# A change to a kernel

A Trainium2 kernel in raw Bass. Each change is traced through the code before it is run; then its result is given, and at the end why.

## The kernel

This version passes the check below. Parts that the changes do not touch are left out, as marked.

~~~python
from contextlib import ExitStack
import concourse.bass as bass
from concourse import mybir
P = 128
F32 = mybir.dt.float32
I32 = mybir.dt.int32
ALU = mybir.AluOpType
ACT = mybir.ActivationFunctionType
AX_X = mybir.AxisListType.X
GROUP = 4
GROUPS = 4
RING = GROUP * GROUPS
MIN_SLOTS = 20
TOP = 8
DICE_EPS = 0.001
BN_EPS = 1e-05
CHUNK = 256
def recommender_kernel(nc, items, users, history, item_table, user_table, W1, b1, g1, be1, a1,
                       W2, b2, g2, be2, a2, W3, b3, out):
    B, HIST = history.shape
    N_ITEM, D = item_table.shape
    N_USER = user_table.shape[0]
    D_IN, D1 = W1.shape
    D2 = W2.shape[1]
    TILES = B // P
    KX, M1, M2 = D_IN // P, D1 // P, D2 // P
    spans = [(0, P), (P, P)] + [(b, CHUNK) for b in range(CHUNK, B, CHUNK)]
    N_SPANS = len(spans)
    NARROW = 2
    QUARTER = 4 * P
    Z_DVE = 3
    KEYS = -(-HIST // TOP) * TOP
    BINS = HIST + 1
    LAST = N_USER - 1
    SLOTS = TILES * HIST
    COLS = SLOTS + HIST + 2 * RING
    PAIRS = SLOTS // GROUP + TILES + 1
    assert D == P and D_IN == 3 * P and B % CHUNK == 0 and TILES * P == B
    assert KEYS <= D and CHUNK == 2 * P
    with ExitStack() as ctx:
        def sb(name, shape, dt=F32):
            return ctx.enter_context(nc.sbuf_tensor(name, shape, dt))
        def sem(name):
            return ctx.enter_context(nc.semaphore(name))
# ... lines 45 to 47 left out
        wide = sb("wide", [P, 4 * B])
        work = sb("work", [P, 3 * M1 * CHUNK])
        prep_room = h1.rearrange("p m b -> p (m b)")
        user_rows = prep_room[:, 0:B].rearrange("p (t d) -> p t d", d=D)
        item_rows = prep_room[:, B:2 * B].rearrange("p (t d) -> p t d", d=D)
        at = 2 * B
        n_idx = TILES * HIST
        hist_raw = prep_room[:, at:at + n_idx].bitcast(I32)
        hist_fix = prep_room[:, at + n_idx:at + 2 * n_idx]
        at += 2 * n_idx
        keys = prep_room[:, at:at + TILES * KEYS].rearrange("p (t k) -> p t k", k=KEYS)
        at += TILES * KEYS
        n_bins = BINS * TILES
        in_bin = prep_room[:, at:at + n_bins]
        upto = prep_room[:, at + n_bins:at + 2 * n_bins]
        goes_on = prep_room[:, at + 2 * n_bins:at + 3 * n_bins]
        at += 3 * n_bins
        hot_b = prep_room[:, at:at + TILES * P].rearrange("p (t b) -> p t b", b=P)
        assert at + TILES * P <= M1 * B
        USER, ITEM = KEYS, KEYS + D
        ROW = KEYS + 2 * D
        ranked = wide[:, 0:TILES * ROW].rearrange("p (t x) -> p t x", x=ROW)
        slot_no = wide[:, TILES * ROW:TILES * ROW + COLS]
        assert TILES * ROW + COLS <= 4 * B
        stream = work[:, 0:COLS].bitcast(I32)
# ... lines 73 to 81 left out
        ids_neg = sb("ids_neg", [P, 2 * TILES])
        ids_fix = sb("ids_fix", [P, 2 * TILES])
        ids = sb("ids", [P, 2 * TILES], I32)
        lasts = sb("lasts", [P, TILES])
        bin_no = sb("bin_no", [P, BINS])
        col_no = sb("col_no", [P, P])
        tile_floor = sb("tile_floor", [P, TILES + 1])
        user_no = sb("user_no", [P, TILES])
        not_before = sb("not_before", [P, P])
        first_only = sb("first_only", [P, P])
        bin_rows = sb("bin_rows", [P, BINS])
        bin_ends = sb("bin_ends", [P, BINS])
        bin_base = sb("bin_base", [P, BINS])
        rank = sb("rank", [P, TILES])
        reached = sb("reached", [P, TILES, TILES + 1])
        hot_a = sb("hot_a", [P, TILES, TILES])
        rank_a = sb("rank_a", [P, TILES])
        rank_b = sb("rank_b", [P, TILES])
        placed = sb("placed", [P, TILES, 2 * TILES])
        perm = sb("perm", [P, TILES], I32)
        ranked_lasts = sb("ranked_lasts", [P, TILES])
        left = sb("left", [P, TILES])
        slots = sb("slots", [P, TILES])
        ends_f = sb("ends_f", [P, TILES + 1])
        ends = sb("ends", [P, TILES + 1], I32)
# ... lines 107 to 121 left out
        mean_of1 = sb("mean_of1", [P, P])
        ones = sb("ones", [P, P])
        n_par = 3 * M1 + 4 * M2
# ... lines 125 to 144 left out
        var_eps = sb("var_eps", [P, 1])
# ... lines 146 to 159 left out
        by_user = nc.dram_tensor("by_user", [B, ROW], F32).ap()
        by_tile = by_user.rearrange("(t p) x -> p t x", p=P)
        ps = ctx.enter_context(nc.psum_tensor("ps", [P, 8, 512], F32))
        ids_ps = ps[:, 0, 0:2 * TILES]
        bins_ps = ps[:, 0, 64:64 + BINS]
        before_ps = ps[:, 1, 0:BINS]
        placed_ps = ps[:, 2, 0:2 * TILES]
        fewest_ps = ps[:, 3, 0:TILES]
        par_ps = ps[:, 7, 0:n_par]
        pooled_ps = ps[:, 1, 0:P]
        l1_ps = ps[:, 2:4, :].rearrange("p a (m b) -> p (a m) b", b=P)
        user_now = ps[:, 4, 0:D]
# ... lines 172 to 187 left out
        prep = sem("prep")
        ids_float = sem("ids_float")
        ids_ready = sem("ids_ready")
        rows_landed = [sem(f"rows_landed{i}") for i in range(4)]
        keys_fixed = sem("keys_fixed")
        by_user_kept = sem("by_user_kept")
        bins_counted = sem("bins_counted")
        bins_summed = sem("bins_summed")
        places_ready = sem("places_ready")
        placed_done = sem("placed_done")
        perm_ready = sem("perm_ready")
        lasts_ranked = sem("lasts_ranked")
        fewest_spread = sem("fewest_spread")
        plan_ready = sem("plan_ready")
        par_turned = sem("par_turned")
        par_ready = sem("par_ready")
        ranked_landed = [sem(f"ranked_landed{t}") for t in range(TILES)]
        slot_no_made = sem("slot_no_made")
        turned = sem("turned")
        both_kept = sem("both_kept")
# ... lines 208 to 213 left out
        user_set = sem("user_set")
# ... lines 215 to 270 left out
        N_CONSTS = 9
        def hold(eng, semaphore, value):
            if not isinstance(value, int):
                eng.wait_ge(semaphore, value)
                eng.sem_inc(passed, 1)
            elif value > 0:
                eng.wait_ge(semaphore, value)
        def end_of(eng, t):
            return eng.value_load(ends[0:1, t + 1:t + 2], min_val=MIN_SLOTS * (t + 1), max_val=HIST * (t + 1))
        def pipelined(step):
            for i in range(N_SPANS + 5):
                step(i, lambda lag, i=i: 0 <= i - lag < N_SPANS)
        def chunk(c):
            return slice(spans[c][0], spans[c][0] + spans[c][1])
        def tiles_of(c):
            return range(spans[c][0] // P, (spans[c][0] + spans[c][1]) // P)
        def dev_of(c):
            return dev[c % 3][:, 0:M1 * spans[c][1]]
        def by_block(flat, m):
            return flat.rearrange("p (m b) -> p m b", m=m)
        def stats_of(c):
            return () if c == 0 else (0, slice(0, CHUNK)) if c == 1 else (c - 1, chunk(c))
        def by_other(c):
            return range(3, M1) if c == 0 else range(M1 - 2, M1)
        def others(c):
            return sum(len(by_other(x)) for x in range(1, c + 1))
        block = ctx.enter_context(nc.Block())
        @block.sync
        def _(sp):
            sp.dma_start(ids_raw[0:TILES, :], users.rearrange("(t p) -> t p", p=P)).then_inc(ids_loaded, 16)
            sp.dma_start(ids_raw[TILES:2 * TILES, :], items.rearrange("(t p) -> t p", p=P)).then_inc(ids_loaded, 16)
            sp.dma_start(hist_raw.rearrange("p (t h) -> p t h", h=HIST),
                         history.rearrange("(t p) h -> p t h", p=P)).then_inc(hist_loaded, 16)
            sp.dma_start(last_row[:, :], user_table[LAST:LAST + 1, :].to_broadcast([P, D])).then_inc(last_loaded, 16)
            at = 0
            for v, m in ((b1, M1), (g1, M1), (be1, M1), (b2, M2), (g2, M2), (be2, M2)):
                sp.dma_start(par_rows[at:at + m, :], v.rearrange("(m p) -> m p", p=P)).then_inc(par_loaded, 16)
                at += m
            sp.dma_start(par_rows[at:at + M2, :], W3.rearrange("(m p) a -> m (p a)", p=P)).then_inc(par_loaded, 16)
            for i, a in enumerate((a1, a2)):
                sp.dma_start(alphas[:, i:i + 1], a.rearrange("(a b) -> a b", a=1).to_broadcast([P, 1])).then_inc(alphas_loaded, 16)
            sp.dma_start(bias3[:, :], b3.rearrange("(a b) -> a b", a=1).to_broadcast([P, 1])).then_inc(alphas_loaded, 16)
            sp.dma_start(w1[:, :, :], W1.rearrange("(k p) n -> p k n", p=P)).then_inc(w1_loaded, 16)
            sp.wait_ge(by_user_kept, 16 * 5)
            sp.dma_start(w2[:, :, :], W2.rearrange("(k p) n -> p k n", p=P)).then_inc(w2_loaded, 16)
        @block.gpsimd
        def _(pool):
            nc.gpsimd.memset(ident[:, :], 0.0).then_inc(consts_made, 1)
            pool.wait_ge(consts_made, 1)
            nc.gpsimd.affine_select(out=ident[:, :], in_=ident[:, :], compare_op=ALU.not_equal, fill=1.0,
                                    base=0, pattern=[[-1, P]], channel_multiplier=1).then_inc(consts_made, 1)
            nc.gpsimd.memset(ones[:, :], 1.0).then_inc(consts_made, 1)
            nc.gpsimd.iota(bin_no[:, :], [[1, BINS]], base=0, channel_multiplier=0,
                           allow_small_or_imprecise_dtypes=True).then_inc(consts_made, 1)
            pool.wait_ge(ids_ready, 1)
            for t in range(TILES):
                nc.gpsimd.indirect_dma_start(user_rows[:, t, :], None, user_table,
                                             bass.IndirectOffsetOnAxis(ids[:, t:t + 1], 0)).then_inc(rows_landed[t // 8], 16)
                if t == 0:
                    nc.gpsimd.memset(not_before[:, :], -1.0).then_inc(consts_made, 1)
                    nc.gpsimd.iota(col_no[:, :], [[1, P]], base=1, channel_multiplier=0,
                                   allow_small_or_imprecise_dtypes=True).then_inc(consts_made, 1)
                    nc.gpsimd.iota(tile_floor[:, :], [[P, TILES + 1]], base=1, channel_multiplier=0,
                                   allow_small_or_imprecise_dtypes=True).then_inc(consts_made, 1)
                    nc.gpsimd.iota(user_no[:, :], [[P, TILES]], base=0, channel_multiplier=1,
                                   allow_small_or_imprecise_dtypes=True).then_inc(consts_made, 1)
                    pool.wait_ge(consts_made, 8)
                    nc.gpsimd.affine_select(out=not_before[:, :], in_=not_before[:, :], compare_op=ALU.is_ge, fill=0.0,
                                            base=0, pattern=[[-1, P]], channel_multiplier=1).then_inc(consts_made, 1)
            for t in range(TILES):
                nc.gpsimd.indirect_dma_start(item_rows[:, t, :], None, item_table,
                                             bass.IndirectOffsetOnAxis(ids[:, TILES + t:TILES + t + 1], 0)).then_inc(rows_landed[2 + t // 8], 16)
            nc.gpsimd.memset(mean_of1[:, :], 1.0 / D1).then_inc(slot_no_made, 1)
            nc.gpsimd.memset(var_eps[:, :], D1 * DICE_EPS).then_inc(slot_no_made, 1)
            nc.gpsimd.iota(slot_no, [[1, COLS]], base=0, channel_multiplier=0,
                           allow_small_or_imprecise_dtypes=True).then_inc(slot_no_made, 1)
            pool.wait_ge(perm_ready, 1)
            pool.wait_ge(by_user_kept, 16 * 5)
            for t in range(TILES):
                nc.gpsimd.indirect_dma_start(ranked[:, t, :], None, by_user,
                                             bass.IndirectOffsetOnAxis(perm[:, t:t + 1], 0)).then_inc(ranked_landed[t], 16)
            pool.wait_ge(plan_ready, 1)
            rings = (end_of(pool, TILES - 1) >> 4) + 1
            assert RING == 16
            def gather(q, j):
                s = q * GROUP + j
                nc.gpsimd.indirect_dma_start(rows[:, s, :], None, user_table,
                                             bass.IndirectOffsetOnAxis(slot_idx[:, s:s + 1], 0)).then_inc(landed[s], 16)
            def relay(q, count):
                for j in range(GROUP):
                    pool.wait_ge(landed[q * GROUP + j], count)
                    pool.sem_inc(arrived if j == GROUP - 1 else passed, 1)
# ... lines 363 to 365 left out
                    gather(q, j)
                    if q and j == GROUP - 2:
                        relay(q - 1, 16)
            with pool.Fori(1, rings) as r:
                for q in range(GROUPS):
                    hold(pool, idx_ready, GROUPS * r + (q + 1))
                    hold(pool, rows_free, GROUPS * r + (q - GROUPS + 1))
# ... lines 373 to 381 left out
            def normalise(c):
                for k in by_other(c):
                    nc.gpsimd.tensor_scalar(h1[:, k, chunk(c)], h1[:, k, chunk(c)], scale1[:, k:k + 1],
                                            shift1[:, k:k + 1], ALU.mult, ALU.add).then_inc(normed_other, 1)
# ... lines 386 to 400 left out
        def _(dve):
# ... lines 402 to 414 left out
            dve.sem_inc(ids_ready, 1)
            nc.vector.memset(keys[:, :, HIST:KEYS], -float(LAST)).then_inc(prep, 1)
            nc.vector.memset(ends_f[:, 0:1], 0.0).then_inc(prep, 1)
            dve.wait_ge(hist_loaded, 16)
            nc.vector.tensor_scalar(hist_fix, hist_raw, 0.0, float(N_USER), ALU.is_lt, ALU.mult).then_inc(prep, 1)
            dve.wait_ge(prep, 8)
            nc.vector.tensor_tensor(hist_fix, hist_raw, hist_fix, ALU.add).then_inc(prep, 1)
            dve.wait_ge(prep, 9)
            nc.vector.tensor_scalar(hist_fix, hist_fix, -1.0, 0.0, ALU.mult, ALU.min).then_inc(prep, 1)
            dve.wait_ge(prep, 10)
            own = keys[:, :, 0:HIST]
            by_key = hist_fix.rearrange("p (t h) -> p t h", h=HIST)
            nc.vector.tensor_scalar(own, by_key, -float(LAST), None, ALU.max).then_inc(keys_fixed, 1)
            nc.vector.tensor_scalar(hist_fix, hist_fix, -float(LAST), None, ALU.is_le).then_inc(prep, 1)
            dve.wait_ge(prep, 11)
            nc.vector.tensor_reduce(lasts[:, :], by_key, AX_X, ALU.add).then_inc(prep, 1)
            dve.wait_ge(consts_made, N_CONSTS)
            dve.wait_ge(prep, 12)
            bins3 = in_bin.rearrange("p (c t) -> p c t", t=TILES)
            upto3 = upto.rearrange("p (c t) -> p c t", t=TILES)
            nc.vector.tensor_tensor(bins3, lasts[:, :].unsqueeze(1).to_broadcast([P, BINS, TILES]),
                                    bin_no[:, :].unsqueeze(2).to_broadcast([P, BINS, TILES]), ALU.is_equal).then_inc(prep, 1)
            dve.wait_ge(prep, 13)
            nc.vector.tensor_reduce(bin_rows[:, :], bins3, AX_X, ALU.add).then_inc(bins_counted, 1)
            nc.vector.memset(goes_on, 1.0).then_inc(prep, 1)
            dve.wait_ge(prep, 14)
            nc.vector.memset(goes_on.rearrange("p (c t) -> p c t", t=TILES)[:, :, 0:1], 0.0).then_inc(prep, 1)
            dve.wait_ge(bins_summed, 2)
            nc.vector.tensor_tensor_scan(bin_ends[:, :], ones[:, 0:BINS], bins_ps, 0.0, ALU.mult, ALU.add).then_inc(prep, 1)
            dve.wait_ge(prep, 16)
            nc.vector.tensor_tensor(bin_base[:, :], bin_ends[:, :], before_ps, ALU.add).then_inc(prep, 1)
            dve.wait_ge(prep, 17)
            first_t = bins3[:, :, 0]
            nc.vector.tensor_tensor(first_t, first_t, bin_base[:, :], ALU.add).then_inc(prep, 1)
            dve.wait_ge(prep, 18)
            nc.vector.tensor_tensor_scan(upto, goes_on, in_bin, 0.0, ALU.mult, ALU.add).then_inc(prep, 1)
            dve.wait_ge(prep, 19)
            nc.vector.tensor_tensor(first_t, first_t, bin_base[:, :], ALU.subtract).then_inc(prep, 1)
            dve.wait_ge(prep, 20)
            nc.vector.tensor_tensor(upto, upto, in_bin, ALU.mult).then_inc(prep, 1)
            dve.wait_ge(prep, 21)
            nc.vector.tensor_reduce(rank[:, :], upto3.rearrange("p c t -> p t c"), AX_X, ALU.add).then_inc(prep, 1)
            dve.wait_ge(prep, 22)
            nc.vector.tensor_tensor(reached[:, :, :], rank[:, :].unsqueeze(2).to_broadcast([P, TILES, TILES + 1]),
                                    tile_floor[:, :].unsqueeze(1).to_broadcast([P, TILES, TILES + 1]), ALU.is_ge).then_inc(prep, 1)
            dve.wait_ge(prep, 23)
            nc.vector.tensor_reduce(rank_a[:, :], reached[:, :, 1:TILES + 1], AX_X, ALU.add).then_inc(prep, 1)
            nc.vector.tensor_tensor(hot_a[:, :, :], reached[:, :, 0:TILES], reached[:, :, 1:TILES + 1], ALU.subtract).then_inc(prep, 1)
            dve.wait_ge(prep, 24)
            nc.vector.scalar_tensor_tensor(rank_b[:, :], rank_a[:, :], -float(P), rank[:, :], ALU.mult, ALU.add).then_inc(prep, 1)
            dve.wait_ge(prep, 25)
            nc.vector.tensor_tensor(placed[:, :, 0:TILES], hot_a[:, :, :],
                                    user_no[:, :].unsqueeze(2).to_broadcast([P, TILES, TILES]), ALU.mult).then_inc(prep, 1)
            nc.vector.tensor_tensor(placed[:, :, TILES:2 * TILES], hot_a[:, :, :],
                                    lasts[:, :].unsqueeze(2).to_broadcast([P, TILES, TILES]), ALU.mult).then_inc(prep, 1)
            dve.wait_ge(prep, 26)
            nc.vector.tensor_tensor(hot_b, rank_b[:, :].unsqueeze(2).to_broadcast([P, TILES, P]),
                                    col_no[:, :].unsqueeze(1).to_broadcast([P, TILES, P]), ALU.is_equal).then_inc(prep, 1)
            dve.wait_ge(prep, 29)
            dve.sem_inc(places_ready, 1)
            nc.vector.memset(first_only[:, :], 0.0).then_inc(prep, 1)
            dve.wait_ge(prep, 30)
            nc.vector.memset(first_only[0:1, :], 1.0).then_inc(prep, 1)
            nc.vector.memset(stream, 0).then_inc(prep, 1)
            dve.wait_ge(placed_done, 1)
            nc.vector.tensor_copy(perm[:, :], placed_ps[:, 0:TILES]).then_inc(perm_ready, 1)
            dve.wait_ge(prep, 31)
            nc.vector.tensor_copy(ranked_lasts[:, :], placed_ps[:, TILES:2 * TILES]).then_inc(lasts_ranked, 1)
            dve.wait_ge(fewest_spread, 1)
            nc.vector.tensor_scalar(left[:, :], fewest_ps, float(HIST - MIN_SLOTS), None, ALU.min).then_inc(prep, 1)
            dve.wait_ge(prep, 33)
            nc.vector.tensor_scalar(slots[:, :], left[:, :], -1.0, float(HIST), ALU.mult, ALU.add).then_inc(prep, 1)
            dve.wait_ge(prep, 34)
            nc.vector.tensor_tensor_scan(ends_f[:, 1:TILES + 1], ones[:, 0:TILES], slots[:, :], 0.0, ALU.mult, ALU.add).then_inc(prep, 1)
            dve.wait_ge(prep, 35)
            nc.vector.tensor_copy(ends[:, :], ends_f[:, :]).then_inc(prep, 1)
            dve.wait_ge(prep, 36)
            dve.sem_inc(plan_ready, 1)
            begin = [0]
            for t in range(TILES):
                begin.append(end_of(dve, t))
            def find_top(t, before):
                hold(dve, keys_cut, before)
                nc.vector.max(top[:, :], ranked[:, t, 0:KEYS]).then_inc(top_found, 1)
            def hand_top(col, before):
                hold(dve, top_found, before + 1)
                nc.vector.tensor_scalar(stream[:, bass.ds(col, TOP)], top[:, :], -1.0, None, ALU.mult).then_inc(sorted_out, 1)
            def cut_top(t, before):
                hold(dve, sorted_out, before + 1)
                of = ranked[:, t, 0:KEYS]
                nc.vector.match_replace(of, top[:, :], of, -float(LAST)).then_inc(keys_cut, 1)
            dve.wait_ge(ranked_landed[0], 16)
            for r in range(RING // TOP):
                find_top(0, r)
                hand_top(r * TOP, r)
                cut_top(0, r)
            nc.vector.tensor_copy(slot_idx[:, :], stream[:, 0:RING]).then_inc(idx_ready, GROUPS)
            first_rounds = (begin[1] + (2 * TOP - 1)) >> 3
            with dve.Fori(RING // TOP, first_rounds) as r:
                find_top(0, r)
                hand_top(r * TOP, r)
# ... lines 516 to 530 left out
            def layer1_stats(t):
                dve.wait_ge(l1_kept, M1 * (t + 1))
                for m in range(M1):
                    nc.vector.bn_stats(stats1[:, m, t, :], h1[:, m, t * P:(t + 1) * P]).then_inc(stats_done, 1)
# ... lines 535 to 553 left out
            for t in range(TILES):
                g0, g1 = begin[t] >> 2 if t else 0, begin[t + 1] >> 2
                assert GROUP == 4
                if t:
                    hold(dve, scored, g0 + t)
                else:
                    dve.wait_ge(ranked_landed[0], 16)
                nc.vector.tensor_copy(user_now, ranked[:, t, USER:USER + D]).then_inc(user_set, 1)
                dve.wait_ge(user_set, t + 1)
                nc.vector.tensor_tensor_reduce(last_prod[:, :], last_row[:, :], user_now, 1.0, 0.0,
# ... lines 564 to 566 left out
                    dve.wait_ge(last_ready, t)
                nc.vector.tensor_scalar(last_weight[:, :], last_score[:, :], left[:, t:t + 1], None,
                                        ALU.mult).then_inc(last_weighed, 1)
                if t + 1 < TILES:
                    dve.wait_ge(ranked_landed[t + 1], 16)
                with dve.Fori(0, g1 - g0) as r:
                    g = (dve.snap(r + g0) if t else r).with_bounds(max_val=HIST * (t + 1) // GROUP - 1)
# ... lines 574 to 716 left out
            def finish(t):
                dve.wait_ge(y_summed, t + 1)
                nc.vector.tensor_scalar(y_col[:, t:t + 1], y_sum[:, t:t + 1], rest2[:, 0:1], bias3[:, 0:1],
                                        ALU.mult, ALU.add).then_inc(y_kept, 1)
# ... lines 721 to 727 left out
            finish(TILES - 1)
        @block.scalar
        def _(act):
            act.wait_ge(keys_fixed, 1)
            act.wait_ge(prep, 7)
            act.dma_start(by_tile[:, :, 0:KEYS], keys).then_inc(by_user_kept, 16)
            for i in range(4):
                act.wait_ge(rows_landed[i], 16 * 8)
                of, x = ((user_rows, USER), (item_rows, ITEM))[i // 2]
                half = slice(8 * (i % 2), 8 * (i % 2) + 8)
                act.dma_start(by_tile[:, half, x:x + D], of[:, half, :]).then_inc(by_user_kept, 16)
            act.wait_ge(last_loaded, 16)
            act.wait_ge(par_ready, 2)
            act.wait_ge(slot_no_made, 3)
            for k in range(M2):
                nc.scalar.activation(w3_diag[:, k, :], ident[:, :], ACT.Copy, scale=w3c[:, k:k + 1]).then_inc(w3_spread, 1)
# ... lines 744 to 747 left out
            def keep_layer1(t, first):
                act.wait_ge(l1_done, 2 * t + first // 4 + 1)
                if t == TILES - 1:
                    act.wait_ge(stats_done, M1 * t + first + 4)
                for m in range(first, first + 4):
                    nc.scalar.activation(h1[:, m, t * P:(t + 1) * P], l1_ps[:, m, :], ACT.Identity,
                                         bias=b1c[:, m:m + 1]).then_inc(l1_kept, 1)
            def scale_rows(g, t, after):
                hold(act, scored, g + (t + 1))
                for j in range(GROUP):
                    hold(act, slot_summed, g * GROUP + (t * GROUP + j - GROUP + 1 + GROUP))
                    nc.scalar.activation(scaled[:, j, :], rows[:, bass.ds((g & (GROUPS - 1)) * GROUP + j, 1), :], ACT.Copy,
                                         scale=score[:, bass.ds(g * GROUP + (t * GROUP + j), 1)]).then_inc(
                                             slot_scaled if j < GROUP - 1 else after, 1)
# ... lines 762 to 785 left out
            def normalise(c):
                for k in range(M1):
                    if k not in by_other(c):
                        nc.scalar.activation(h1[:, k, chunk(c)], h1[:, k, chunk(c)], ACT.Identity,
                                             bias=shift1[:, k:k + 1], scale=scale1[:, k:k + 1]).then_inc(normed_act, 1)
# ... lines 791 to 838 left out
        def _(pe):
            pe.wait_ge(consts_made, 3)
            pe.wait_ge(ids_float, 1)
            nc.tensor.transpose(ids_ps, ids_f[:, :], ident[0:2 * TILES, 0:2 * TILES]).then_inc(ids_turned, 1)
            pe.wait_ge(par_loaded, 16 * 7)
            nc.tensor.transpose(par_ps, par_rows[:, :], ident[0:n_par, 0:n_par]).then_inc(par_turned, 1)
            pe.wait_ge(consts_made, N_CONSTS)
            pe.wait_ge(bins_counted, 1)
            pe.wait_ge(ids_ready, 1)
            nc.tensor.matmul(bins_ps, ones[:, :], bin_rows[:, :], start=True, stop=True).then_inc(bins_summed, 1)
            nc.tensor.matmul(before_ps, not_before[:, :], bin_rows[:, :], start=True, stop=True).then_inc(bins_summed, 1)
            pe.wait_ge(places_ready, 1)
            for t in range(TILES):
                mm = nc.tensor.matmul(placed_ps, hot_b[:, t, :], placed[:, t, :], start=(t == 0), stop=(t == TILES - 1))
            mm.then_inc(placed_done, 1)
            pe.wait_ge(lasts_ranked, 1)
            nc.tensor.matmul(fewest_ps, first_only[:, :], ranked_lasts[:, :], start=True, stop=True).then_inc(fewest_spread, 1)
            pe.wait_ge(w1_loaded, 16)
            pe.wait_ge(plan_ready, 1)
            begin = [0]
            for t in range(TILES):
# ... lines 860 to 877 left out
            def add_rows(g, t, end):
                for j in range(GROUP):
# ... lines 880 to 885 left out
                    nc.tensor.matmul(pooled_ps, scaled[:, j, :], ident[:, :], start=False, stop=False,
                                     skip_group_check=True).then_inc(slot_summed, 1)
            for t in range(TILES):
                g0, g1 = begin[t] >> 2 if t else 0, begin[t + 1] >> 2
                pe.wait_ge(ranked_landed[t], 16)
                if t:
                    pe.wait_ge(both_kept, t)
                nc.tensor.transpose(turn_ps[:, 0:P], ranked[:, t, USER:USER + D], ident[:, :])
                nc.tensor.transpose(turn_ps[:, P:2 * P], ranked[:, t, ITEM:ITEM + D], ident[:, :]).then_inc(turned, 1)
                pe.wait_ge(last_ready, t + 1)
                if t:
# ... lines 897 to 968 left out
            def turn(t):
                for k in range(M2):
                    mm = nc.tensor.transpose(turned_ps[t % 4][:, k * P:(k + 1) * P], h2[:, k, t * P:(t + 1) * P], ident[:, :])
                mm.then_inc(z_turned, 1)
            def weigh_turned(t):
                for k in range(M2):
                    mm = nc.tensor.matmul(weighted_ps[t % 4][:, k * P:(k + 1) * P], h2[:, k, t * P:(t + 1) * P], w3_diag[:, k, :],
                                          start=True, stop=True)
                mm.then_inc(z_weighted, 1)
# ... lines 978 to 997 left out
_INS = ['r_items', 'r_users', 'r_history_users', 'L0_rec_item_table', 'L0_rec_user_table', 'L0_rec_W1', 'L0_rec_b1',
        'L0_rec_g1', 'L0_rec_be1', 'L0_rec_a1', 'L0_rec_W2', 'L0_rec_b2', 'L0_rec_g2', 'L0_rec_be2', 'L0_rec_a2',
        'L0_rec_W3', 'L0_rec_b3']
_OUTS = [((2048, 1), 'float32')]
def kernel(**inputs):
# ... lines 1003 to 1008 left out
    for name in _INS:
        a = _np.ascontiguousarray(inputs[name])
        arrays[f"in_{name}_dram"] = a
        args.append(nc.dram_tensor(f"in_{name}_dram", a.shape, _mybir.dt.from_np(a.dtype), kind="ExternalInput").ap())
    for i, (shape, dtype) in enumerate(_OUTS):
        dt = _mybir.dt.from_np(_np.dtype(dtype))
        args.append(nc.dram_tensor(f"out_{i}_dram", shape, dt, kind="ExternalOutput").ap())
# ... lines 1016 to 1020 left out
~~~

## The check

Each version is built for the chip and then run in the instruction-level simulator with its race detector on. The run must end, and the outputs must be finite and agree with the reference within bounds. A version can fail by a data race, a semaphore race, a deadlock, NaN or inf, wrong values, a read of memory that it has not written, or a refusal by the build. The simulator fills memory that was never written with NaN and refuses most reads of bytes that still belong to an earlier tile.

## Change 1, to the kernel above

~~~diff
--- before.py
+++ after.py
@@ -48,24 +48,23 @@
         wide = sb("wide", [P, 4 * B])
         work = sb("work", [P, 3 * M1 * CHUNK])
         prep_room = h1.rearrange("p m b -> p (m b)")
-        user_rows = prep_room[:, 0:B].rearrange("p (t d) -> p t d", d=D)
-        item_rows = prep_room[:, B:2 * B].rearrange("p (t d) -> p t d", d=D)
-        at = 2 * B
+        USER, ITEM = KEYS, KEYS + D
+        ROW = KEYS + 2 * D
+        people = prep_room[:, 0:TILES * ROW].rearrange("p (t x) -> p t x", x=ROW)
+        keys = people[:, :, 0:KEYS]
+        at = TILES * ROW
         n_idx = TILES * HIST
         hist_raw = prep_room[:, at:at + n_idx].bitcast(I32)
         hist_fix = prep_room[:, at + n_idx:at + 2 * n_idx]
+        first_places = prep_room[:, at:at + TILES * P].rearrange("p (t b) -> p t b", b=P)
         at += 2 * n_idx
-        keys = prep_room[:, at:at + TILES * KEYS].rearrange("p (t k) -> p t k", k=KEYS)
-        at += TILES * KEYS
         n_bins = BINS * TILES
-        in_bin = prep_room[:, at:at + n_bins]
+        goes_on = prep_room[:, at:at + n_bins]
         upto = prep_room[:, at + n_bins:at + 2 * n_bins]
-        goes_on = prep_room[:, at + 2 * n_bins:at + 3 * n_bins]
-        at += 3 * n_bins
+        at += 2 * n_bins
         hot_b = prep_room[:, at:at + TILES * P].rearrange("p (t b) -> p t b", b=P)
-        assert at + TILES * P <= M1 * B
-        USER, ITEM = KEYS, KEYS + D
-        ROW = KEYS + 2 * D
+        second_places = prep_room[:, at + TILES * P:at + 2 * TILES * P].rearrange("p (t b) -> p t b", b=P)
+        assert at + 2 * TILES * P <= M1 * B and TILES * P <= 2 * n_idx
         ranked = wide[:, 0:TILES * ROW].rearrange("p (t x) -> p t x", x=ROW)
         slot_no = wide[:, TILES * ROW:TILES * ROW + COLS]
         assert TILES * ROW + COLS <= 4 * B
@@ -82,9 +81,8 @@
         ids_neg = sb("ids_neg", [P, 2 * TILES])
         ids_fix = sb("ids_fix", [P, 2 * TILES])
         ids = sb("ids", [P, 2 * TILES], I32)
-        lasts = sb("lasts", [P, TILES])
         bin_no = sb("bin_no", [P, BINS])
-        col_no = sb("col_no", [P, P])
+        col_no = sb("col_no", [P, 2 * P])
         tile_floor = sb("tile_floor", [P, TILES + 1])
         user_no = sb("user_no", [P, TILES])
         not_before = sb("not_before", [P, P])
@@ -92,11 +90,9 @@
         bin_rows = sb("bin_rows", [P, BINS])
         bin_ends = sb("bin_ends", [P, BINS])
         bin_base = sb("bin_base", [P, BINS])
-        rank = sb("rank", [P, TILES])
         reached = sb("reached", [P, TILES, TILES + 1])
         hot_a = sb("hot_a", [P, TILES, TILES])
         rank_a = sb("rank_a", [P, TILES])
-        rank_b = sb("rank_b", [P, TILES])
         placed = sb("placed", [P, TILES, 2 * TILES])
         perm = sb("perm", [P, TILES], I32)
         ranked_lasts = sb("ranked_lasts", [P, TILES])
@@ -163,9 +159,19 @@
         ids_ps = ps[:, 0, 0:2 * TILES]
         bins_ps = ps[:, 0, 64:64 + BINS]
         before_ps = ps[:, 1, 0:BINS]
+        lasts = ps[:, 1, P:P + TILES]
+        rank = ps[:, 1, P + TILES:P + 2 * TILES]
+        rank_b = ps[:, 1, P + 2 * TILES:P + 3 * TILES]
+        four_banks = ps[:, 3:7, :].rearrange("p a f -> p (a f)")
+        wrap = four_banks[:, 0:n_idx]
+        in_bin = four_banks[:, 0:n_bins]
+        first_keys_ps = ps[:, 6, 0:KEYS]
+        first_user_ps = ps[:, 5, 0:D]
+        first_item_ps = ps[:, 7, 0:D]
+        second_ps = ps[:, 6, 0:ROW]
         placed_ps = ps[:, 2, 0:2 * TILES]
         fewest_ps = ps[:, 3, 0:TILES]
-        par_ps = ps[:, 7, 0:n_par]
+        par_ps = ps[:, 0, 256:256 + n_par]
         pooled_ps = ps[:, 1, 0:P]
         l1_ps = ps[:, 2:4, :].rearrange("p a (m b) -> p (a m) b", b=P)
         user_now = ps[:, 4, 0:D]
@@ -193,6 +199,7 @@
         by_user_kept = sem("by_user_kept")
         bins_counted = sem("bins_counted")
         bins_summed = sem("bins_summed")
+        places_found = sem("places_found")
         places_ready = sem("places_ready")
         placed_done = sem("placed_done")
         perm_ready = sem("perm_ready")
@@ -201,6 +208,9 @@
         plan_ready = sem("plan_ready")
         par_turned = sem("par_turned")
         par_ready = sem("par_ready")
+        first_placed = sem("first_placed")
+        second_placed = sem("second_placed")
+        tile_kept = sem("tile_kept")
         ranked_landed = [sem(f"ranked_landed{t}") for t in range(TILES)]
         slot_no_made = sem("slot_no_made")
         turned = sem("turned")
@@ -311,6 +321,14 @@
                 sp.dma_start(alphas[:, i:i + 1], a.rearrange("(a b) -> a b", a=1).to_broadcast([P, 1])).then_inc(alphas_loaded, 16)
             sp.dma_start(bias3[:, :], b3.rearrange("(a b) -> a b", a=1).to_broadcast([P, 1])).then_inc(alphas_loaded, 16)
             sp.dma_start(w1[:, :, :], W1.rearrange("(k p) n -> p k n", p=P)).then_inc(w1_loaded, 16)
+            sp.wait_ge(keys_fixed, 1)
+            sp.wait_ge(prep, 7)
+            sp.dma_start(by_tile[:, :, 0:KEYS], keys).then_inc(by_user_kept, 16)
+            for i in range(4):
+                sp.wait_ge(rows_landed[i], 16 * 8)
+                x = (USER, ITEM)[i // 2]
+                half = slice(8 * (i % 2), 8 * (i % 2) + 8)
+                sp.dma_start(by_tile[:, half, x:x + D], people[:, half, x:x + D]).then_inc(by_user_kept, 16)
             sp.wait_ge(by_user_kept, 16 * 5)
             sp.dma_start(w2[:, :, :], W2.rearrange("(k p) n -> p k n", p=P)).then_inc(w2_loaded, 16)
         @block.gpsimd
@@ -322,13 +340,17 @@
             nc.gpsimd.memset(ones[:, :], 1.0).then_inc(consts_made, 1)
             nc.gpsimd.iota(bin_no[:, :], [[1, BINS]], base=0, channel_multiplier=0,
                            allow_small_or_imprecise_dtypes=True).then_inc(consts_made, 1)
+            nc.gpsimd.memset(mean_of1[:, :], 1.0 / D1).then_inc(slot_no_made, 1)
+            nc.gpsimd.memset(var_eps[:, :], D1 * DICE_EPS).then_inc(slot_no_made, 1)
+            nc.gpsimd.iota(slot_no, [[1, COLS]], base=0, channel_multiplier=0,
+                           allow_small_or_imprecise_dtypes=True).then_inc(slot_no_made, 1)
             pool.wait_ge(ids_ready, 1)
             for t in range(TILES):
-                nc.gpsimd.indirect_dma_start(user_rows[:, t, :], None, user_table,
+                nc.gpsimd.indirect_dma_start(people[:, t, USER:USER + D], None, user_table,
                                              bass.IndirectOffsetOnAxis(ids[:, t:t + 1], 0)).then_inc(rows_landed[t // 8], 16)
                 if t == 0:
                     nc.gpsimd.memset(not_before[:, :], -1.0).then_inc(consts_made, 1)
-                    nc.gpsimd.iota(col_no[:, :], [[1, P]], base=1, channel_multiplier=0,
+                    nc.gpsimd.iota(col_no[:, :], [[1, 2 * P]], base=1, channel_multiplier=0,
                                    allow_small_or_imprecise_dtypes=True).then_inc(consts_made, 1)
                     nc.gpsimd.iota(tile_floor[:, :], [[P, TILES + 1]], base=1, channel_multiplier=0,
                                    allow_small_or_imprecise_dtypes=True).then_inc(consts_made, 1)
@@ -338,20 +360,8 @@
                     nc.gpsimd.affine_select(out=not_before[:, :], in_=not_before[:, :], compare_op=ALU.is_ge, fill=0.0,
                                             base=0, pattern=[[-1, P]], channel_multiplier=1).then_inc(consts_made, 1)
             for t in range(TILES):
-                nc.gpsimd.indirect_dma_start(item_rows[:, t, :], None, item_table,
+                nc.gpsimd.indirect_dma_start(people[:, t, ITEM:ITEM + D], None, item_table,
                                              bass.IndirectOffsetOnAxis(ids[:, TILES + t:TILES + t + 1], 0)).then_inc(rows_landed[2 + t // 8], 16)
-            nc.gpsimd.memset(mean_of1[:, :], 1.0 / D1).then_inc(slot_no_made, 1)
-            nc.gpsimd.memset(var_eps[:, :], D1 * DICE_EPS).then_inc(slot_no_made, 1)
-            nc.gpsimd.iota(slot_no, [[1, COLS]], base=0, channel_multiplier=0,
-                           allow_small_or_imprecise_dtypes=True).then_inc(slot_no_made, 1)
-            pool.wait_ge(perm_ready, 1)
-            pool.wait_ge(by_user_kept, 16 * 5)
-            for t in range(TILES):
-                nc.gpsimd.indirect_dma_start(ranked[:, t, :], None, by_user,
-                                             bass.IndirectOffsetOnAxis(perm[:, t:t + 1], 0)).then_inc(ranked_landed[t], 16)
-            pool.wait_ge(plan_ready, 1)
-            rings = (end_of(pool, TILES - 1) >> 4) + 1
-            assert RING == 16
             def gather(q, j):
                 s = q * GROUP + j
                 nc.gpsimd.indirect_dma_start(rows[:, s, :], None, user_table,
@@ -366,6 +376,14 @@
                     gather(q, j)
                     if q and j == GROUP - 2:
                         relay(q - 1, 16)
+            pool.wait_ge(perm_ready, 1)
+            pool.wait_ge(by_user_kept, 16 * 5)
+            for t in range(2, TILES):
+                nc.gpsimd.indirect_dma_start(ranked[:, t, :], None, by_user,
+                                             bass.IndirectOffsetOnAxis(perm[:, t:t + 1], 0)).then_inc(ranked_landed[t], 16)
+            pool.wait_ge(plan_ready, 1)
+            rings = (end_of(pool, TILES - 1) >> 4) + 1
+            assert RING == 16
             with pool.Fori(1, rings) as r:
                 for q in range(GROUPS):
                     hold(pool, idx_ready, GROUPS * r + (q + 1))
@@ -415,84 +433,68 @@
             dve.sem_inc(ids_ready, 1)
             nc.vector.memset(keys[:, :, HIST:KEYS], -float(LAST)).then_inc(prep, 1)
             nc.vector.memset(ends_f[:, 0:1], 0.0).then_inc(prep, 1)
+            nc.vector.memset(goes_on, 1.0).then_inc(prep, 1)
+            dve.wait_ge(prep, 8)
+            nc.vector.memset(goes_on.rearrange("p (c t) -> p c t", t=TILES)[:, :, 0:1], 0.0).then_inc(prep, 1)
             dve.wait_ge(hist_loaded, 16)
-            nc.vector.tensor_scalar(hist_fix, hist_raw, 0.0, float(N_USER), ALU.is_lt, ALU.mult).then_inc(prep, 1)
-            dve.wait_ge(prep, 8)
-            nc.vector.tensor_tensor(hist_fix, hist_raw, hist_fix, ALU.add).then_inc(prep, 1)
-            dve.wait_ge(prep, 9)
-            nc.vector.tensor_scalar(hist_fix, hist_fix, -1.0, 0.0, ALU.mult, ALU.min).then_inc(prep, 1)
+            nc.vector.tensor_scalar(wrap, hist_raw, 0.0, -float(N_USER), ALU.is_lt, ALU.mult).then_inc(prep, 1)
             dve.wait_ge(prep, 10)
-            own = keys[:, :, 0:HIST]
+            nc.vector.scalar_tensor_tensor(hist_fix, hist_raw, -1.0, wrap, ALU.mult, ALU.add).then_inc(prep, 1)
+            dve.wait_ge(prep, 11)
             by_key = hist_fix.rearrange("p (t h) -> p t h", h=HIST)
-            nc.vector.tensor_scalar(own, by_key, -float(LAST), None, ALU.max).then_inc(keys_fixed, 1)
+            nc.vector.tensor_scalar(keys[:, :, 0:HIST], by_key, 0.0, -float(LAST), ALU.min, ALU.max).then_inc(keys_fixed, 1)
             nc.vector.tensor_scalar(hist_fix, hist_fix, -float(LAST), None, ALU.is_le).then_inc(prep, 1)
-            dve.wait_ge(prep, 11)
-            nc.vector.tensor_reduce(lasts[:, :], by_key, AX_X, ALU.add).then_inc(prep, 1)
+            dve.wait_ge(prep, 12)
+            nc.vector.tensor_reduce(lasts, by_key, AX_X, ALU.add).then_inc(prep, 1)
             dve.wait_ge(consts_made, N_CONSTS)
-            dve.wait_ge(prep, 12)
+            dve.wait_ge(prep, 13)
             bins3 = in_bin.rearrange("p (c t) -> p c t", t=TILES)
             upto3 = upto.rearrange("p (c t) -> p c t", t=TILES)
-            nc.vector.tensor_tensor(bins3, lasts[:, :].unsqueeze(1).to_broadcast([P, BINS, TILES]),
+            nc.vector.tensor_tensor(bins3, lasts.unsqueeze(1).to_broadcast([P, BINS, TILES]),
                                     bin_no[:, :].unsqueeze(2).to_broadcast([P, BINS, TILES]), ALU.is_equal).then_inc(prep, 1)
-            dve.wait_ge(prep, 13)
+            dve.wait_ge(prep, 14)
             nc.vector.tensor_reduce(bin_rows[:, :], bins3, AX_X, ALU.add).then_inc(bins_counted, 1)
-            nc.vector.memset(goes_on, 1.0).then_inc(prep, 1)
-            dve.wait_ge(prep, 14)
-            nc.vector.memset(goes_on.rearrange("p (c t) -> p c t", t=TILES)[:, :, 0:1], 0.0).then_inc(prep, 1)
             dve.wait_ge(bins_summed, 2)
             nc.vector.tensor_tensor_scan(bin_ends[:, :], ones[:, 0:BINS], bins_ps, 0.0, ALU.mult, ALU.add).then_inc(prep, 1)
+            dve.wait_ge(prep, 15)
+            nc.vector.tensor_tensor(bin_base[:, :], bin_ends[:, :], before_ps, ALU.add).then_inc(prep, 1)
             dve.wait_ge(prep, 16)
-            nc.vector.tensor_tensor(bin_base[:, :], bin_ends[:, :], before_ps, ALU.add).then_inc(prep, 1)
-            dve.wait_ge(prep, 17)
             first_t = bins3[:, :, 0]
             nc.vector.tensor_tensor(first_t, first_t, bin_base[:, :], ALU.add).then_inc(prep, 1)
+            dve.wait_ge(prep, 17)
+            nc.vector.tensor_tensor_scan(upto, goes_on, in_bin, 0.0, ALU.mult, ALU.add).then_inc(prep, 1)
             dve.wait_ge(prep, 18)
-            nc.vector.tensor_tensor_scan(upto, goes_on, in_bin, 0.0, ALU.mult, ALU.add).then_inc(prep, 1)
+            nc.vector.tensor_tensor(first_t, first_t, bin_base[:, :], ALU.subtract).then_inc(prep, 1)
             dve.wait_ge(prep, 19)
-            nc.vector.tensor_tensor(first_t, first_t, bin_base[:, :], ALU.subtract).then_inc(prep, 1)
+            nc.vector.tensor_tensor(upto, upto, in_bin, ALU.mult).then_inc(prep, 1)
             dve.wait_ge(prep, 20)
-            nc.vector.tensor_tensor(upto, upto, in_bin, ALU.mult).then_inc(prep, 1)
+            nc.vector.tensor_reduce(rank, upto3.rearrange("p c t -> p t c"), AX_X, ALU.add).then_inc(prep, 1)
             dve.wait_ge(prep, 21)
-            nc.vector.tensor_reduce(rank[:, :], upto3.rearrange("p c t -> p t c"), AX_X, ALU.add).then_inc(prep, 1)
+            def find_places(places, t):
+                return nc.vector.tensor_tensor(places, rank.unsqueeze(2).to_broadcast([P, TILES, P]),
+                                               col_no[:, t * P:(t + 1) * P].unsqueeze(1).to_broadcast([P, TILES, P]), ALU.is_equal)
+            find_places(first_places, 0).then_inc(places_found, 1)
+            nc.vector.tensor_tensor(reached[:, :, :], rank.unsqueeze(2).to_broadcast([P, TILES, TILES + 1]),
+                                    tile_floor[:, :].unsqueeze(1).to_broadcast([P, TILES, TILES + 1]), ALU.is_ge).then_inc(prep, 1)
             dve.wait_ge(prep, 22)
-            nc.vector.tensor_tensor(reached[:, :, :], rank[:, :].unsqueeze(2).to_broadcast([P, TILES, TILES + 1]),
-                                    tile_floor[:, :].unsqueeze(1).to_broadcast([P, TILES, TILES + 1]), ALU.is_ge).then_inc(prep, 1)
-            dve.wait_ge(prep, 23)
             nc.vector.tensor_reduce(rank_a[:, :], reached[:, :, 1:TILES + 1], AX_X, ALU.add).then_inc(prep, 1)
             nc.vector.tensor_tensor(hot_a[:, :, :], reached[:, :, 0:TILES], reached[:, :, 1:TILES + 1], ALU.subtract).then_inc(prep, 1)
+            dve.wait_ge(prep, 23)
+            nc.vector.scalar_tensor_tensor(rank_b, rank_a[:, :], -float(P), rank, ALU.mult, ALU.add).then_inc(prep, 1)
             dve.wait_ge(prep, 24)
-            nc.vector.scalar_tensor_tensor(rank_b[:, :], rank_a[:, :], -float(P), rank[:, :], ALU.mult, ALU.add).then_inc(prep, 1)
-            dve.wait_ge(prep, 25)
             nc.vector.tensor_tensor(placed[:, :, 0:TILES], hot_a[:, :, :],
                                     user_no[:, :].unsqueeze(2).to_broadcast([P, TILES, TILES]), ALU.mult).then_inc(prep, 1)
             nc.vector.tensor_tensor(placed[:, :, TILES:2 * TILES], hot_a[:, :, :],
-                                    lasts[:, :].unsqueeze(2).to_broadcast([P, TILES, TILES]), ALU.mult).then_inc(prep, 1)
-            dve.wait_ge(prep, 26)
-            nc.vector.tensor_tensor(hot_b, rank_b[:, :].unsqueeze(2).to_broadcast([P, TILES, P]),
-                                    col_no[:, :].unsqueeze(1).to_broadcast([P, TILES, P]), ALU.is_equal).then_inc(prep, 1)
-            dve.wait_ge(prep, 29)
+                                    lasts.unsqueeze(2).to_broadcast([P, TILES, TILES]), ALU.mult).then_inc(prep, 1)
+            dve.wait_ge(prep, 25)
+            nc.vector.tensor_tensor(hot_b, rank_b.unsqueeze(2).to_broadcast([P, TILES, P]),
+                                    col_no[:, 0:P].unsqueeze(1).to_broadcast([P, TILES, P]), ALU.is_equal).then_inc(prep, 1)
+            dve.wait_ge(prep, 28)
             dve.sem_inc(places_ready, 1)
+            nc.vector.memset(stream, 0).then_inc(prep, 1)
             nc.vector.memset(first_only[:, :], 0.0).then_inc(prep, 1)
             dve.wait_ge(prep, 30)
             nc.vector.memset(first_only[0:1, :], 1.0).then_inc(prep, 1)
-            nc.vector.memset(stream, 0).then_inc(prep, 1)
-            dve.wait_ge(placed_done, 1)
-            nc.vector.tensor_copy(perm[:, :], placed_ps[:, 0:TILES]).then_inc(perm_ready, 1)
-            dve.wait_ge(prep, 31)
-            nc.vector.tensor_copy(ranked_lasts[:, :], placed_ps[:, TILES:2 * TILES]).then_inc(lasts_ranked, 1)
-            dve.wait_ge(fewest_spread, 1)
-            nc.vector.tensor_scalar(left[:, :], fewest_ps, float(HIST - MIN_SLOTS), None, ALU.min).then_inc(prep, 1)
-            dve.wait_ge(prep, 33)
-            nc.vector.tensor_scalar(slots[:, :], left[:, :], -1.0, float(HIST), ALU.mult, ALU.add).then_inc(prep, 1)
-            dve.wait_ge(prep, 34)
-            nc.vector.tensor_tensor_scan(ends_f[:, 1:TILES + 1], ones[:, 0:TILES], slots[:, :], 0.0, ALU.mult, ALU.add).then_inc(prep, 1)
-            dve.wait_ge(prep, 35)
-            nc.vector.tensor_copy(ends[:, :], ends_f[:, :]).then_inc(prep, 1)
-            dve.wait_ge(prep, 36)
-            dve.sem_inc(plan_ready, 1)
-            begin = [0]
-            for t in range(TILES):
-                begin.append(end_of(dve, t))
             def find_top(t, before):
                 hold(dve, keys_cut, before)
                 nc.vector.max(top[:, :], ranked[:, t, 0:KEYS]).then_inc(top_found, 1)
@@ -503,12 +505,29 @@
                 hold(dve, sorted_out, before + 1)
                 of = ranked[:, t, 0:KEYS]
                 nc.vector.match_replace(of, top[:, :], of, -float(LAST)).then_inc(keys_cut, 1)
-            dve.wait_ge(ranked_landed[0], 16)
+            dve.wait_ge(tile_kept, 1)
             for r in range(RING // TOP):
                 find_top(0, r)
                 hand_top(r * TOP, r)
                 cut_top(0, r)
             nc.vector.tensor_copy(slot_idx[:, :], stream[:, 0:RING]).then_inc(idx_ready, GROUPS)
+            find_places(second_places, 1).then_inc(places_found, 1)
+            dve.wait_ge(placed_done, 1)
+            nc.vector.tensor_copy(perm[:, :], placed_ps[:, 0:TILES]).then_inc(perm_ready, 1)
+            nc.vector.tensor_copy(ranked_lasts[:, :], placed_ps[:, TILES:2 * TILES]).then_inc(lasts_ranked, 1)
+            dve.wait_ge(fewest_spread, 1)
+            nc.vector.tensor_scalar(left[:, :], fewest_ps, float(HIST - MIN_SLOTS), None, ALU.min).then_inc(prep, 1)
+            dve.wait_ge(prep, 32)
+            nc.vector.tensor_scalar(slots[:, :], left[:, :], -1.0, float(HIST), ALU.mult, ALU.add).then_inc(prep, 1)
+            dve.wait_ge(prep, 33)
+            nc.vector.tensor_tensor_scan(ends_f[:, 1:TILES + 1], ones[:, 0:TILES], slots[:, :], 0.0, ALU.mult, ALU.add).then_inc(prep, 1)
+            dve.wait_ge(prep, 34)
+            nc.vector.tensor_copy(ends[:, :], ends_f[:, :]).then_inc(prep, 1)
+            dve.wait_ge(prep, 35)
+            dve.sem_inc(plan_ready, 1)
+            begin = [0]
+            for t in range(TILES):
+                begin.append(end_of(dve, t))
             first_rounds = (begin[1] + (2 * TOP - 1)) >> 3
             with dve.Fori(RING // TOP, first_rounds) as r:
                 find_top(0, r)
@@ -557,7 +576,7 @@
                 if t:
                     hold(dve, scored, g0 + t)
                 else:
-                    dve.wait_ge(ranked_landed[0], 16)
+                    dve.wait_ge(tile_kept, 2)
                 nc.vector.tensor_copy(user_now, ranked[:, t, USER:USER + D]).then_inc(user_set, 1)
                 dve.wait_ge(user_set, t + 1)
                 nc.vector.tensor_tensor_reduce(last_prod[:, :], last_row[:, :], user_now, 1.0, 0.0,
@@ -567,7 +586,9 @@
                     dve.wait_ge(last_ready, t)
                 nc.vector.tensor_scalar(last_weight[:, :], last_score[:, :], left[:, t:t + 1], None,
                                         ALU.mult).then_inc(last_weighed, 1)
-                if t + 1 < TILES:
+                if t == 0:
+                    dve.wait_ge(tile_kept, 4)
+                elif t + 1 < TILES:
                     dve.wait_ge(ranked_landed[t + 1], 16)
                 with dve.Fori(0, g1 - g0) as r:
                     g = (dve.snap(r + g0) if t else r).with_bounds(max_val=HIST * (t + 1) // GROUP - 1)
@@ -728,14 +749,14 @@
             finish(TILES - 1)
         @block.scalar
         def _(act):
-            act.wait_ge(keys_fixed, 1)
-            act.wait_ge(prep, 7)
-            act.dma_start(by_tile[:, :, 0:KEYS], keys).then_inc(by_user_kept, 16)
-            for i in range(4):
-                act.wait_ge(rows_landed[i], 16 * 8)
-                of, x = ((user_rows, USER), (item_rows, ITEM))[i // 2]
-                half = slice(8 * (i % 2), 8 * (i % 2) + 8)
-                act.dma_start(by_tile[:, half, x:x + D], of[:, half, :]).then_inc(by_user_kept, 16)
+            act.wait_ge(first_placed, 1)
+            nc.scalar.activation(ranked[:, 0, 0:KEYS], first_keys_ps, ACT.Copy).then_inc(tile_kept, 1)
+            act.wait_ge(first_placed, 2)
+            nc.scalar.activation(ranked[:, 0, USER:USER + D], first_user_ps, ACT.Copy).then_inc(tile_kept, 1)
+            act.wait_ge(first_placed, 3)
+            nc.scalar.activation(ranked[:, 0, ITEM:ITEM + D], first_item_ps, ACT.Copy).then_inc(tile_kept, 1)
+            act.wait_ge(second_placed, 1)
+            nc.scalar.activation(ranked[:, 1, :], second_ps, ACT.Copy).then_inc(tile_kept, 1)
             act.wait_ge(last_loaded, 16)
             act.wait_ge(par_ready, 2)
             act.wait_ge(slot_no_made, 3)
@@ -840,19 +861,34 @@
             pe.wait_ge(consts_made, 3)
             pe.wait_ge(ids_float, 1)
             nc.tensor.transpose(ids_ps, ids_f[:, :], ident[0:2 * TILES, 0:2 * TILES]).then_inc(ids_turned, 1)
+            pe.wait_ge(ids_ready, 1)
             pe.wait_ge(par_loaded, 16 * 7)
             nc.tensor.transpose(par_ps, par_rows[:, :], ident[0:n_par, 0:n_par]).then_inc(par_turned, 1)
             pe.wait_ge(consts_made, N_CONSTS)
             pe.wait_ge(bins_counted, 1)
-            pe.wait_ge(ids_ready, 1)
             nc.tensor.matmul(bins_ps, ones[:, :], bin_rows[:, :], start=True, stop=True).then_inc(bins_summed, 1)
             nc.tensor.matmul(before_ps, not_before[:, :], bin_rows[:, :], start=True, stop=True).then_inc(bins_summed, 1)
+            def place(place_ps, places, x):
+                for t in range(TILES):
+                    mm = nc.tensor.matmul(place_ps, places[:, t, :], people[:, t, x], start=(t == 0), stop=(t == TILES - 1))
+                return mm
+            pe.wait_ge(places_found, 1)
+            place(first_keys_ps, first_places, slice(0, KEYS)).then_inc(first_placed, 1)
             pe.wait_ge(places_ready, 1)
             for t in range(TILES):
                 mm = nc.tensor.matmul(placed_ps, hot_b[:, t, :], placed[:, t, :], start=(t == 0), stop=(t == TILES - 1))
             mm.then_inc(placed_done, 1)
             pe.wait_ge(lasts_ranked, 1)
             nc.tensor.matmul(fewest_ps, first_only[:, :], ranked_lasts[:, :], start=True, stop=True).then_inc(fewest_spread, 1)
+            for i in (0, 1):
+                pe.wait_ge(rows_landed[i], 16 * 8)
+            place(first_user_ps, first_places, slice(USER, USER + D)).then_inc(first_placed, 1)
+            for i in (2, 3):
+                pe.wait_ge(rows_landed[i], 16 * 8)
+            place(first_item_ps, first_places, slice(ITEM, ITEM + D)).then_inc(first_placed, 1)
+            pe.wait_ge(places_found, 2)
+            pe.wait_ge(tile_kept, 1)
+            place(second_ps, second_places, slice(0, ROW)).then_inc(second_placed, 1)
             pe.wait_ge(w1_loaded, 16)
             pe.wait_ge(plan_ready, 1)
             begin = [0]
@@ -887,7 +923,10 @@
                                      skip_group_check=True).then_inc(slot_summed, 1)
             for t in range(TILES):
                 g0, g1 = begin[t] >> 2 if t else 0, begin[t + 1] >> 2
-                pe.wait_ge(ranked_landed[t], 16)
+                if t < 2:
+                    pe.wait_ge(tile_kept, 3 + t)
+                else:
+                    pe.wait_ge(ranked_landed[t], 16)
                 if t:
                     pe.wait_ge(both_kept, t)
                 nc.tensor.transpose(turn_ps[:, 0:P], ranked[:, t, USER:USER + D], ident[:, :])
~~~

### Trace

1. The diff in order.
 - SBUF views: `people` replaces `user_rows`, `item_rows` and the separate `keys`. `first_places` aliases `hist_raw`/`hist_fix`, and `second_places` follows `hot_b`.
 - Buffers: `col_no` widens to 2P. `lasts`, `rank`, `rank_b` and `in_bin` move to PSUM, where `wrap` is new.
 - PSUM: new placement outputs in banks 5, 6 and 7. `par_ps` moves from bank 7 to bank 0.
 - Semaphores: `places_found`, `first_placed`, `second_placed`, `tile_kept`.
 - SP takes over the `by_user` stores from ACT.
 - Pool: `slot_no` is made earlier, the first ring gathers precede the `perm` gathers, and those start at tile 2.
 - DVE: `prep` is renumbered, and the top search precedes the plan.
 - ACT gets four copies, PE four placement groups. The waits for tiles 0 and 1 change.

2. Do the views fit? B = 2048 gives TILES = 16. The value of HIST is not printed. The assert `TILES * P <= 2 * n_idx` needs 2048 <= 32·HIST, so HIST >= 64. `KEYS <= D` caps it at 128. At HIST = 100, KEYS = 104, ROW = 360 and `people` = 5760 columns. Then n_idx = 1600 and n_bins = 1616, so `at` = 5760 + 3200 + 3232 = 12192, and adding 4096 gives 16288. M1 = 8, as `keep_layer1` in fours suggests, allows 16384. The new assert fits closely there, but the dimensions that decide it are not printed.

3. PSUM extents with the same numbers: `wrap` and `in_bin` run from bank 3 to bank 6, columns up to 64 and 80. `second_ps` is 360 columns and one bank. `lasts`, `rank` and `rank_b` take bank 1 columns 128 to 176, beyond `before_ps` at 0 to 101. All are fp32, which fits PSUM: a matmul writes fp32 there and VectorE 4-byte dtypes.

4. Does any DVE instruction take two PSUM tensors? The Trainium skill's PSUM page says the second would read as zeros.
 - `scalar_tensor_tensor(hist_fix, hist_raw, -1.0, wrap` has one.
 - `bins3` pairs `lasts` with SBUF `bin_no`.
 - The `first_t` operations pair `in_bin` with `bin_base`.
 - The scan pairs SBUF `goes_on` with `in_bin`.
 - `rank_b` pairs SBUF `rank_a` with `rank`.
 - `find_places` and `hot_b` pair with `col_no`.
 - `placed` pairs `hot_a` with `lasts`.
 Each has one.

5. The `prep` count. The old wait for 8 after three increments means five hidden ones.
 - keys 6, ends_f 7, goes_on 8, its zero column 9, wrap 10, hist_fix 11, is_le 12, lasts 13, bins3 14.
 - bin_ends 15, bin_base 16, first_t 17, upto 18, subtract 19, multiply 20, rank 21.
 - reached 22, rank_a 23, hot_a 24, rank_b 25, placed 26 and 27, hot_b 28.
 - stream 29, first_only 30, its row 31, left 32, slots 33, ends_f 34, ends 35.
 Every printed wait names its producer. `rank_b` waits 23 for `rank_a`; `placed` waits 24 for `hot_a`; `hot_b` waits 25 for `rank_b`. SP's wait for 7 covers the key padding at 6.

6. Values. For raw = -1 the new formula gives 1 - N_USER, which is -(N_USER - 1), as before. A raw 5 gives -5. The clip by min 0 and max -LAST follows. `is_le` on the unclipped value decides the same, because clipping at 0 changes only positive values. `rank` starts at 1 and `col_no` at 1, so tile 0 matches 1 to 128 and tile 1 matches 129 to 256. `hot_b` still uses columns 0:P. The matmul sum of one-hot rows reproduces row r of the sorted users.

7. Does `first_places` destroy live history? `lasts` is the last reader of `hist_fix`, at prep 13. The first `find_places` follows the wait for 21. Bank 6 has `in_bin` last read at prep 20, before `places_found` lets PE write `first_keys_ps`. That suspicion ends there.

8. Bank conflicts among printed accesses.
 - PE writes `before_ps` in bank 1 only after `bins_counted`, and DVE then stands at `bins_summed` 2.
 - `find_places(second_places, 1)` reads bank 1, while PE uses banks 2, 3, 5, 7 and 6 until `plan_ready`.
 - `second_ps` waits `tile_kept` 1, so ACT has emptied bank 6.
 - ACT reads bank 5 while PE writes bank 7.
 - DVE reads `placed_ps` in bank 2 while PE waits `lasts_ranked`, and `fewest_ps` in bank 3 is followed by `plan_ready` before layer 1.
 - A start=True matmul clears bits and keeps data, so `lasts` in bank 1 and `par_ps` in bank 0 survive.

9. `par_ps` in bank 0: would the parameter transpose meet DVE reading `ids_ps`? PE now has `pe.wait_ge(ids_ready, 1)` before that transpose. Could this deadlock? Only if DVE waited `par_turned` before `ids_ready`, in left-out lines. The par copy and the bank of `turn_ps` are also left out, so reuse of bank 0, or of bank 6 by the first turn (which waits `tile_kept` 3, not 4), is not decided.

10. Pool order. The first gathers need `idx_ready`. DVE issues that after `tile_kept` 1, which needs `first_placed` 1, which needs `places_found` 1 and the keys, none of them dependent on Pool's later work. Pool then waits `perm_ready`, which DVE reaches by `placed_done`. PE gets `placed_done` without any gather. PE's rows wait is met by the gathers Pool issued earlier. The chain has no cycle. `ranked_landed[0]` and `[1]` have no printed waiter left: DVE at t = 0 waits `tile_kept` 4 and at t = 1 waits `ranked_landed[2]`.

11. Tile 0 no longer waits for `by_user_kept`. Can ACT write h1 over `people` while SP's stores read it? `keep_layer1` waits `l1_done`. MIN_SLOTS = 20 means tile 0 has at least five groups, and the first ring holds four. Group 4 is gathered in the `Fori(1, rings)`, after Pool's `wait_ge(by_user_kept, 16 * 5)`. The pooled sum of tile 0 needs group 4, so a finished layer 1 implies finished stores. PE's reads of `people` precede its own layer 1. The slot count supplies the missing order.

12. First reads of placed rows. DVE's `find_top(0, r)` waits `tile_kept` 1, the keys; `user_now` waits 2; PE's turn waits 3 for the item rows and 4 for tile 1. ACT increments in that order. `second_places` reads all of `people` after every `rows_landed` wait. `stream` is zeroed at 29, before the wait for 30 that precedes `hand_top`.

13. Weighing: no printed line gives a fault. The riskiest new access is h1 over `people`, closed by Pool's `by_user_kept` wait ahead of group 4. The bank of `turn_ps` and the parameter copy leave residual risk. The forecast is that it passes.

Verdict before the run: it passes the check (chance of passing: 69 in 100).

### Result

The version passed the check. It also gave the right result on a Trainium2 chip.

## Why change 1 passed

A near version failed with a data race:

~~~text
PsumBankConflict: PSUM bank conflict (core 0): DVE WRITE(ps) and the earlier PE WRITE(ps) both use PSUM bank 4, partitions 0-31, and nothing orders them: the earlier instruction is PE instruction #69 and engine DVE is only synchronized with PE instructions through #53.
Prior Instruction I-10739 :  PE Matmult out=[dt.float32@ps_set+2048:[[4096, 128], [1, 128]]] in=[dt.float32@h1_set+5632:[[16384, 128], [1, 128]], dt.float32@h1_set+7680:[[16384, 128], [1, 128]]] start_tensor_calc=False stop_tensor_calc=True tile_size=(128, 128) tile_position=(0, 0)  update:S[first_placed]++1
[cut]
~~~

From that version to this one:

~~~diff
--- before.py
+++ after.py
@@ -168,9 +168,9 @@
         first_keys_ps = ps[:, 6, 0:KEYS]
         first_user_ps = ps[:, 5, 0:D]
-        first_item_ps = ps[:, 4, 0:D]
+        first_item_ps = ps[:, 7, 0:D]
         second_ps = ps[:, 6, 0:ROW]
         placed_ps = ps[:, 2, 0:2 * TILES]
         fewest_ps = ps[:, 3, 0:TILES]
-        par_ps = ps[:, 7, 0:n_par]
+        par_ps = ps[:, 0, 256:256 + n_par]
         pooled_ps = ps[:, 1, 0:P]
         l1_ps = ps[:, 2:4, :].rearrange("p a (m b) -> p (a m) b", b=P)
@@ -382,6 +382,4 @@
                 nc.gpsimd.indirect_dma_start(ranked[:, t, :], None, by_user,
                                              bass.IndirectOffsetOnAxis(perm[:, t:t + 1], 0)).then_inc(ranked_landed[t], 16)
-                if t == 3:
-                    relay(GROUPS - 1, 16)
             pool.wait_ge(plan_ready, 1)
             rings = (end_of(pool, TILES - 1) >> 4) + 1
@@ -864,9 +862,9 @@
             pe.wait_ge(ids_float, 1)
             nc.tensor.transpose(ids_ps, ids_f[:, :], ident[0:2 * TILES, 0:2 * TILES]).then_inc(ids_turned, 1)
+            pe.wait_ge(ids_ready, 1)
             pe.wait_ge(par_loaded, 16 * 7)
             nc.tensor.transpose(par_ps, par_rows[:, :], ident[0:n_par, 0:n_par]).then_inc(par_turned, 1)
             pe.wait_ge(consts_made, N_CONSTS)
             pe.wait_ge(bins_counted, 1)
-            pe.wait_ge(ids_ready, 1)
             nc.tensor.matmul(bins_ps, ones[:, :], bin_rows[:, :], start=True, stop=True).then_inc(bins_summed, 1)
             nc.tensor.matmul(before_ps, not_before[:, :], bin_rows[:, :], start=True, stop=True).then_inc(bins_summed, 1)
~~~

The tightest place is PSUM bank 4. DVE writes `user_now = ps[:, 4, 0:D]` after only `dve.wait_ge(tile_kept, 2)`, which covers the user rows and not the item group. `first_item_ps = ps[:, 7, 0:D]` keeps PE's concurrent item placement out of that bank.

The near version had `first_item_ps = ps[:, 4, 0:D]`. Its message names a PE write at `ps_set+2048`, which is 4 · 512, updating `first_placed`. The operands `h1_set+5632` and `h1_set+7680` match t = 15 of `people`'s item columns and of `first_places` with KEYS = 104. DVE was ordered through PE #53 and the write is #69, a gap of 16 matmuls, the length of the item group. The DVE partner is likely the `tensor_copy` to `user_now`.

Bank 7 was `par_ps`'s. It now sits in bank 0, beside `ids_ps`, and `pe.wait_ge(ids_ready, 1)` before the parameter transpose keeps PE off bank 0 until DVE has signalled that the ids are ready. The lines that read `ids_ps` and `par_ps` are left out; the printed scan that reads `bins_ps` in bank 0 waits for `bins_summed` 2.

The rule comes from the message and the Trainium skill's PSUM page: two engines on one bank and quadrant need an order, even at different addresses.

The trace in hindsight. The forecast was right. Steps 8 to 11 carried it, but step 8 paired "ACT reads bank 5 while PE writes bank 7" and omitted DVE's write of `user_now` in bank 4 against PE's item group, the place where the near version broke. Step 13 named another access as the riskiest. Step 9 did name the `ids_ready` wait for bank 0. The pass settles, for the simulator, its doubts about a deadlock there, the parameter copy and `turn_ps`, all resting on left-out lines. Step 2 assumed HIST = 100; the message's offsets give KEYS = 104 and 16384 columns of h1, which agree with its sums.

To carry over. When placement outputs move between PSUM banks, list every other engine's access to the new bank; for each that comes after the group, check that the semaphore value it waits for covers the last matmul of the group written there, and for each that comes before it, that PE is ordered after it.
